# Audio tower: decay convolution, attention and routed experts over a batch

A Trainium2 kernel in raw Bass, and a series of changes to it. Each change is traced through the code, then its result is given.

The attention phase is a software pipeline over steps b from -3 to B, in which one step mixes a new batch element, normalises and projects another (`front`), takes score maxima for a third, attends a fourth and finishes a fifth. Sixteen dense products per step pass in one fixed order through two PSUM banks, `bank_dense`: the tensor engine fills a bank, the scalar engine often takes its F32R high part, and the vector engine takes the remainder, with `dense_done`, `dense_hi` and `dense_read` counting. Most operands are kept as hi and lo parts, and three of the four part products are summed; `q_rows` and `k_rows` hold these parts in strips of 64 partitions, with the row maxima in rows `ROWS` and `ROWS + 1` of the `q_rows` strips. The Pool engine masks probabilities, joins the head strips and multiplies by the reciprocal sums. The expert phase runs a second pipeline with its own banks, in which `normed_T`, `router` and `comb_T` share `bank_prep` and order between engines is made by explicit semaphore counts.

## The inputs

The reference program's inputs, by name, type and shape:

~~~text
x: float32 [32, 375, 256]
L0_tok_Wv: float32 [256, 256]
L0_tok_bv: float32 [256]
L0_tok_Wo: float32 [256, 256]
L0_tok_bo: float32 [256]
L0_tok_decay_w: float32 [32]
L0_attn_wq: float32 [256, 256]
L0_attn_bq: float32 [256]
L0_attn_wk: float32 [256, 256]
L0_attn_bk: float32 [256]
L0_attn_wv: float32 [256, 256]
L0_attn_bv: float32 [256]
L0_attn_wo: float32 [256, 256]
L0_attn_bo: float32 [256]
L0_ffn_router_w: float32 [256, 16]
L0_ffn_wg_r: float32 [16, 256, 64]
L0_ffn_wu_r: float32 [16, 256, 64]
L0_ffn_wd_r: float32 [16, 64, 256]
L0_ffn_wg_s: float32 [2, 256, 128]
L0_ffn_wu_s: float32 [2, 256, 128]
L0_ffn_wd_s: float32 [2, 128, 256]
~~~

## The kernel

This version passes the check below. Parts that the changes do not touch are left out, as marked.

~~~python
from contextlib import ExitStack
import concourse.bass as bass
from concourse import mybir
F32 = mybir.dt.float32
F32R = mybir.dt.float32r
BF16 = mybir.dt.bfloat16
U32 = mybir.dt.uint32
ALU = mybir.AluOpType
ACT = mybir.ActivationFunctionType
AX = mybir.AxisListType
P = 128
BANK = 512
EPS = 1e-5
MASKED = -3.0e38
class Shapes:
    def __init__(self, x, decay_w, wg_r, wg_s):
        self.B, self.S_in, self.D = x.shape
        self.TAPS = decay_w.shape[0]
        self.S = self.S_in + 1
        self.KC = self.D // P
        self.H = 16
        self.HD = self.D // self.H
# ... lines 23 to 31 left out
def wait_alone(eng, semaphore, value, passed):
    eng.wait_ge(semaphore, value)
    eng.sem_inc(passed, 1)
class ExpertWeights:
    def __init__(self, sh, sb, sem, router_w, wg_r, wu_r, wd_r, wg_s, wu_s, wd_s):
        self.sh = sh
        C = sh.RC + sh.NS
# ... lines 39 to 45 left out
    def load(self, eng, name):
        sh, RC, C = self.sh, self.sh.RC, self.sh.RC + self.sh.NS
        router_w, wg_r, wu_r, wd_r, wg_s, wu_s, wd_s = self.sources
        def one(dst, src):
            eng.dma_start(dst, src).then_inc(self.loaded[name], 16)
        if name in ("gate", "up"):
            raw_, routed, common = (self.gate, wg_r, wg_s) if name == "gate" else (self.up, wu_r, wu_s)
            for k in range(2):
                for e2 in range(2):
                    one(raw_[:, k, 0:RC, sh.MR * e2:sh.MR * (e2 + 1)],
                        routed.rearrange("(c e) (k p) m -> e k p c m", e=2, k=2)[e2, k])
                one(raw_[:, k, RC:C, :], common.rearrange("n (k p) m -> k p n m", k=2)[k])
        elif name == "down":
            one(self.down[:, 0:RC, :], wd_r.rearrange("(c e) m d -> (e m) c d", e=2))
            one(self.down[:, RC:C, :], wd_s.rearrange("n m d -> m n d"))
        else:
            one(self.router[:, :, :], router_w.rearrange("(k p) e -> p k e", k=2))
def attention_phase(nc, sem, sh, front, experts, h2_dram, x, tok_Wv, tok_bv, tok_Wo, tok_bo, decay_w,
                    wq, bq, wk, bk, wv, bv, wo, bo):
    S, D, NT, T, B = sh.S, sh.D, sh.NT, sh.T, sh.B
    BAND = P + sh.TAPS
    GROUPS, UNITS = 4, 7
    CUT = [S - P * t for t in range(NT)]
    OFF = [0, CUT[0], CUT[0] + CUT[1]]
    PW = sum(CUT)
    ROWS = 3 * sh.HD
    with ExitStack() as ctx:
        def sb(name, shape, dt=F32):
            return ctx.enter_context(nc.sbuf_tensor(name, shape, dt))
        bank = [ctx.enter_context(nc.psum_tensor(f"bank{i}", [P, BANK], F32)) for i in range(8)]
# ... lines 76 to 160 left out
        taps_dram = nc.dram_tensor("taps_row", [1, P + BAND], F32, kind="Internal").ap()
# ... lines 162 to 165 left out
        with nc.Block() as block:
# ... lines 167 to 181 left out
            MIX_LOADS, QKV_LOADS, LATE_LOADS = 16 * 6, 16 * 5, 16 * 3
# ... lines 183 to 298 left out
        FIRST, LAST = -3, B
        LOOP_FROM, LOOPS = 1, (B - 6) // 2
        DENSE = 16
# ... lines 302 to 319 left out
            def at(self, stage_shift, per, c):
                return (self.b + stage_shift) * per + c + self.i * (2 * per)
            def turn(self, stage_shift, per=1, c=0):
                n = self.b + stage_shift
                return (n // 2) * per + c + self.i * per
            def product(self, name):
                k = self.dense[name]
                return k % 2, k + self.i * (2 * DENSE)
            def read_before(self, name):
                names = self.names(self.real - 1)
                return self.first - len(names) + names.index(name) + 1 + self.i * (2 * DENSE)
        def run_steps(eng, step_fn):
            at = 0
            for b in range(FIRST, LOOP_FROM):
                s = Step(b, 0, at)
                step_fn(s)
                at = s.after
            with eng.Fori(0, LOOPS) as i:
                for b in (LOOP_FROM, LOOP_FROM + 1):
                    s = Step(b, i, at)
                    assert s.after - at == DENSE
                    step_fn(s)
                    at = s.after
            for b in range(LOOP_FROM + 2, LAST - 2 * (LOOPS - 1) + 1):
                s = Step(b, LOOPS - 1, at)
                step_fn(s)
                at = s.after
        assert LOOP_FROM + 2 * LOOPS + 2 < B
        MAX_UNITS = [(0, (0, 1, 2, 3)), (1, (0, 1)), (1, (2, 3)), (2, (0,)), (2, (1,)), (2, (2,)), (2, (3,))]
        EXP_UNITS = [(0, (0,)), (0, (1,)), (0, (2,)), (0, (3,)), (1, (0, 1)), (1, (2, 3)), (2, (0, 1, 2, 3))]
        KEYS_OF = [P, 2 * P, S]
        with nc.Block() as block:
            @block.tensor
            def _(eng):
# ... lines 354 to 372 left out
                def conv(st, j):
                    if j == 0:
                        eng.wait_ge(x_loaded[(st.b + 1) % 2], st.turn(3, 32, 32))
                    ps = open_bank(st, f"conv{j}")
                    xs = x_in[(st.b + 1) % 2]
                    for t in range(NT):
                        n = min(BAND, S - t * P)
                        kk = sh.T_in[t]
                        last = eng.matmul(ps[:, t * P:t * P + n], xs[0:kk, t, j * P:(j + 1) * P],
                                          band[0:kk, 0:n], start=(t == 0), stop=(t == NT - 1),
                                          skip_group_check=True)
                    close(last)
                def by_token(st, name, tiles, lhs, rhs):
# ... lines 386 to 391 left out
                    close(last)
                def hid_rows(st, n):
                    if n == 0:
                        eng.wait_ge(dense_read, st.read_before("conv1"))
                    by_token(st, f"hid{n}", [(0, 1), (2,)][n], mixed, w_mix)
                def normed_T(st, j):
                    ps = open_bank(st, f"nT{j}")
                    if j == 0:
                        eng.wait_ge(normed_done, st.at(2, NT, NT))
                    for t in range(NT):
                        last = eng.transpose(ps[:, t * P:t * P + T[t]], normed[0:T[t], t, j * P:(j + 1) * P],
                                             ident[0:T[t], 0:T[t]])
                    close(last)
                def query_key(st, name, j, w):
                    ps = open_bank(st, f"{name}{j}")
                    if name == "q" and j == 0:
                        par, k = st.product("nT1")
                        eng.wait_ge(dense_read, k + 1)
                    src = nT[st.b % 2]
                    close(split_product(ps[:, 0:S], [([w[0][:, k, j * P:(j + 1) * P], w[1][:, k, j * P:(j + 1) * P]],
                                                      [src[0][:, k, :], src[1][:, k, :]]) for k in range(2)]))
                def values(st, n):
                    by_token(st, f"val{n}", [(0, 1), (2,)][n], nT[(st.b + 1) % 2], w_v)
                def out_rows_(st, n):
                    if n == 0:
                        eng.wait_ge(attn_done, st.at(-1, 2, 2))
                    ps = open_bank(st, f"out{n}")
                    for m, t in enumerate([(0, 1), (2,)][n]):
                        for k in range(2):
                            last = eng.matmul(ps[0:T[t], m * D:(m + 1) * D], attnT[:, k, t * P:t * P + T[t]],
                                              w_o[:, k, :], start=(m == 0 and k == 0), stop=(k == 1),
                                              skip_group_check=True)
                    close(last)
                def max_T(st, half, shift):
                    ps = open_bank(st, f"maxT{half}")
                    eng.wait_ge(max_taken, st.at(shift, GROUPS * UNITS, 2 * UNITS * (half + 1)))
                    for t in range(NT):
                        last = eng.transpose(ps[0:8, t * P:t * P + T[t]], neg_max[0:T[t], t, half, :],
                                             ident[0:T[t], 0:T[t]])
                    close(last)
                def scores_for_max(st, g, u):
                    n = g * UNITS + u
                    par = n % 2
                    if u == 0 and g % 2 == 0:
                        eng.wait_ge(rows_loaded[(st.b + 1) % 2][g // 2], st.turn(1, 224, 224))
                    if not (st.b + 1 == 0 and isinstance(st.i, int) and n < 2):
                        eng.wait_ge(max_taken, st.at(1, GROUPS * UNITS, n - 1))
                    ps = bank_max[par]
                    t, heads = MAX_UNITS[u]
                    q, k = q_rows[(st.b + 1) % 2], k_rows[(st.b + 1) % 2]
                    w = KEYS_OF[t]
                    c = g % 2
                    for m, j in enumerate(heads):
                        slot = 4 * (g // 2) + j
                        eng.matmul(ps[0:T[t], m * w:(m + 1) * w],
                                   q[64 * c:64 * c + 64, slot, t * P:t * P + T[t]],
                                   k[64 * c:64 * c + 64, slot, 0:w], start=(m == 0), stop=False,
                                   skip_group_check=True)
                    d = T[t]
                    dst = ps[0:d, 0:len(heads) * w].rearrange("q (m w) -> q m w", w=w)[:, :, t * P:t * P + d]
                    eng.matmul(dst, ident_bf[0:d, 0:d], causal[0:d, 0:len(heads), 0:d], start=False, stop=True,
                               skip_group_check=True).then_inc(max_scores, 1)
                def scores_for_exp(st, g, u):
                    n = g * UNITS + u
                    par = n % 2
                    if u == 0 and g % 2 == 0:
                        eng.wait_ge(max_loaded[st.b % 2][g // 2], st.turn(0, 64, 64))
                    if not (st.b == 0 and isinstance(st.i, int) and n < 2):
                        eng.wait_ge(exp_done, st.at(0, GROUPS * UNITS, n - 1))
# ... lines 461 to 472 left out
                def products_with_values(st, g, shift, t):
# ... lines 474 to 477 left out
                    if t == 0 and not (st.b == 0 and isinstance(st.i, int) and g < 2):
                        eng.wait_ge(odd_kept if e else even_kept, st.at(shift, 2, g // 2))
                    eng.wait_ge(probs_masked, st.at(shift, GROUPS * NT, g * NT + t + 1))
                    kk = T[t]
# ... lines 482 to 489 left out
                def step(st):
                    for n in range(GROUPS * UNITS):
                        g, u = divmod(n, UNITS)
                        if st.maxima:
                            scores_for_max(st, g, u)
                        if st.attend:
                            scores_for_exp(st, g, u)
                        if st.front and n in (1, 2):
                            hid_rows(st, n - 1)
                        if n == 3 and st.attend:
                            max_T(st, 1, 0)
                        if 2 <= u < 2 + NT:
                            if g == 0 and st.finish:
                                products_with_values(st, 3, -1, u - 2)
                            if g > 0 and st.attend:
                                products_with_values(st, g - 1, 0, u - 2)
                        if st.maxima and n in (5, 26):
                            values(st, (5, 26).index(n))
                        if st.front and n in (7, 8):
                            normed_T(st, n - 7)
                        if st.front and n in (10, 11):
                            query_key(st, "q", n - 10, w_q)
                        if st.front and n in (12, 13):
                            query_key(st, "k", n - 12, w_k)
                        if n == 16 and st.maxima:
                            max_T(st, 0, 1)
                        if st.finish and n in (18, 19):
                            out_rows_(st, n - 18)
                        if st.mix and n in (23, 24):
                            conv(st, n - 23)
                run_steps(eng, step)
            @block.scalar
            def _(eng):
                def take_hi(st, name, dst, rows=P, bias=None):
                    par, k = st.product(name)
                    eng.wait_ge(dense_done, k + 1)
                    src = bank_dense[par][0:rows, 0:S]
                    if bias is None:
                        ins = eng.activation(dst, src, ACT.Copy)
                    else:
                        ins = eng.activation(dst, src, ACT.Identity, bias=bias)
                    ins.then_inc(dense_hi, 1)
                def keep(st, g, shift):
                    half, e = divmod(g, 2)
                    if not (isinstance(st.i, int) and st.b + shift == 0 and half == 0):
                        eng.wait_ge(joined, st.at(shift, 2, half))
                    eng.wait_ge(pv_done, st.at(shift, GROUPS, g + 1))
                    eng.activation(sum_of[e][:, :], bank_pv[e][:, 0:S], ACT.Copy, scale=strip_half[:, 1 - e:2 - e])
                    eng.activation(attn_of[e][:, :], bank_pv[e][:, 0:S], ACT.Copy, scale=strip_half[:, e:e + 1])\
                        .then_inc(odd_kept if e else even_kept, 1)
                def exps(st, g, u):
                    n = g * UNITS + u
# ... lines 542 to 550 left out
                def step(st):
                    for n in range(GROUPS * UNITS):
# ... lines 553 to 561 left out
                        if n in (12, 19, 26) and st.attend:
                            keep(st, (12, 19, 26).index(n), 0)
                        if st.front and n in (10, 11):
                            if n == 10:
                                if not (isinstance(st.i, int) and st.b == -2):
                                    for h in range(2):
                                        eng.wait_ge(rows_loaded[(st.b + 1) % 2][h], st.turn(1, 224, 224))
                            take_hi(st, f"q{n - 10}", q_flat[0][:, n - 10, :], bias=bias_q[:, n - 10:n - 9])
                        if st.front and n in (12, 13):
                            take_hi(st, f"k{n - 12}", k_flat[0][:, n - 12, :], bias=bias_k[:, n - 12:n - 11])
                        if n == 16 and st.maxima:
                            take_hi(st, "maxT0", maxT[0][0:8, 0, :], 8)
                        if st.mix and n in (23, 24):
                            take_hi(st, f"conv{n - 23}", mixed[0][:, n - 23, :])
                run_steps(eng, step)
            @block.vector
            def _(eng):
                HALF_1_AT, HALF_0_AT = (10, 12, 13, 14, 15), (22, 23, 25, 26, 27)
                HI = ["maxT1", "nT0", "nT1", "q0", "q1", "k0", "k1", "maxT0", "conv0", "conv1"]
                def take_lo(st, name, dst, hi, rows=P, bias=None):
                    par, k = st.product(name)
                    eng.wait_ge(dense_hi, st.hi_at + [m for m in HI if m in st.dense].index(name) + 1)
                    src = bank_dense[par][0:rows, 0:S]
                    if bias is None:
                        ins = eng.tensor_tensor(dst, src, hi.bitcast(F32), ALU.subtract)
                    else:
                        ins = eng.scalar_tensor_tensor(out=dst, in0=src, scalar=bias, in1=hi.bitcast(F32),
                                                       op0=ALU.add, op1=ALU.subtract)
                    ins.then_inc(dense_read, 1)
                def maxima(st, g, u):
                    n = g * UNITS + u
                    eng.wait_ge(max_scores, st.at(1, GROUPS * UNITS, n + 1))
                    t, heads = MAX_UNITS[u]
                    hf, e = g // 2, g % 2
                    w = KEYS_OF[t]
                    src = bank_max[n % 2][0:T[t], 0:len(heads) * w].rearrange("q (m w) -> q m w", w=w)
                    first = 4 * e + heads[0]
                    dst = neg_max[0:T[t], t, hf, first:first + len(heads)]
                    eng.tensor_reduce(dst, src, AX.X, ALU.max, negate=True).then_inc(max_taken, 1)
                def hid_out(st, n):
                    par, k = st.product(f"hid{n}")
                    if n == 0 and not (isinstance(st.i, int) and st.b < 0):
                        eng.wait_ge(resid_done, st.at(0, NT, NT))
                    eng.wait_ge(dense_done, k + 1)
                    for m, t in enumerate([(0, 1), (2,)][n]):
                        last = eng.tensor_tensor(hid[st.b % 2][0:T[t], t, :], bank_dense[par][0:T[t], m * D:(m + 1) * D],
                                                 bias_mix[0:T[t], :], ALU.add)
                    last.then_inc(dense_read, 1)
                def norm_stats(st):
                    _, k = st.product("hid1")
                    eng.wait_ge(dense_read, k + 1)
                    for t in range(NT):
                        eng.bn_stats(stats[0:T[t], t, :], hid[st.b % 2][0:T[t], t, :]).then_inc(s_stats, 1)
                    for t in range(NT):
                        wait_alone(eng, s_stats, st.at(2, NT, t + 1), passed_dve)
                        eng.bn_aggr(moments[0:T[t], t, :], stats[0:T[t], t, :]).then_inc(moments_done, 1)
                def norm(st):
                    eng.wait_ge(rstd_done, st.at(2, 1, 1))
                    for t in range(NT):
                        eng.tensor_scalar(normed[0:T[t], t, :], hid[st.b % 2][0:T[t], t, :],
                                          moments[0:T[t], t, 0:1], rstd[0:T[t], t:t + 1],
                                          ALU.subtract, ALU.mult).then_inc(normed_done, 1)
                def values(st, n):
# ... lines 625 to 631 left out
                    last.then_inc(dense_read, 1)
                def out_sum(st, n):
                    if n == 0:
                        eng.wait_ge(resid_done, st.at(-1, NT, NT))
                        if not (isinstance(st.i, int) and st.b - 1 < 2):
                            eng.wait_ge(stored[(st.b - 1) % 2], st.turn(-3, 32, 32))
                    par, k = st.product(f"out{n}")
                    eng.wait_ge(dense_done, k + 1)
                    for m, t in enumerate([(0, 1), (2,)][n]):
                        last = eng.tensor_tensor(out_rows[(st.b - 1) % 2][0:T[t], t, :],
                                          bank_dense[par][0:T[t], m * D:(m + 1) * D],
                                          resid[(st.b - 1) % 2][0:T[t], t, :], ALU.add)
                    last.then_inc(dense_read, 1)
                def gather_sums(st, half, shift, piece):
                    if piece == 0:
                        wait_alone(eng, joined, st.at(shift, 2, half + 1), passed_dve)
                        eng.stream_shuffle(sums[:, :], sums_swapped[:, :], [(i + 16) % 32 for i in range(32)])\
                            .then_inc(sums_ready, 1)
                    else:
                        if piece == 1:
                            eng.wait_ge(sums_ready, st.at(shift, 2, half + 1))
                        cols = slice((piece - 1) * (S // 4), piece * (S // 4))
                        eng.reciprocal(recip[:, cols], sums[:, cols]).then_inc(recip_done, 1)
                def step(st):
                    for n in range(GROUPS * UNITS):
                        g, u = divmod(n, UNITS)
                        if st.maxima:
                            maxima(st, g, u)
                        if st.front and n in (2, 3):
                            hid_out(st, n - 2)
                            if n == 3:
                                norm_stats(st)
                        if n == 4 and st.attend:
                            take_lo(st, "maxT1", maxT[1][0:8, 1, :], maxT[0][0:8, 1, :], 8)
                        if n == 5 and st.front:
                            norm(st)
                        if st.finish and n in HALF_1_AT:
                            gather_sums(st, 1, -1, HALF_1_AT.index(n))
                        if st.maxima and n in (6, 27):
                            values(st, (6, 27).index(n))
                        if st.front and n in (8, 9):
                            j = n - 8
                            take_lo(st, f"nT{j}", nT[st.b % 2][1][:, j, :], nT[st.b % 2][0][:, j, :])
                        if st.front and n in (11, 12):
                            j = n - 11
                            take_lo(st, f"q{j}", q_flat[1][:, j, :], q_flat[0][:, j, :], bias=bias_q[:, j:j + 1])
                        if st.front and n in (13, 14):
                            j = n - 13
                            take_lo(st, f"k{j}", k_flat[1][:, j, :], k_flat[0][:, j, :], bias=bias_k[:, j:j + 1])
                        if n == 17 and st.maxima:
                            take_lo(st, "maxT0", maxT[1][0:8, 0, :], maxT[0][0:8, 0, :], 8)
                        if st.attend and n in HALF_0_AT:
                            gather_sums(st, 0, 0, HALF_0_AT.index(n))
                        if st.finish and n in (19, 20):
                            out_sum(st, n - 19)
                        if st.mix and n in (24, 25):
                            j = n - 24
                            take_lo(st, f"conv{j}", mixed[1][:, j, :], mixed[0][:, j, :])
                hi_count = [0]
                FULL_HI = len(HI)
                def counted(st):
# ... lines 693 to 697 left out
            def _(eng):
# ... lines 699 to 705 left out
                def norm_scale(st):
                    wait_alone(eng, moments_done, st.at(2, NT, NT), passed_pool)
                    eng.tensor_scalar(var_eps[:, :], moments[:, :, 1], EPS, None, ALU.add).then_inc(var_done, 1)
                    eng.wait_ge(var_done, st.at(2, 1, 1))
                    eng.tensor_tensor(rstd[:, :], var_eps[:, :], minus_half[:, :], ALU.pow).then_inc(rstd_done, 1)
                def normalise(st, half, shift):
                    if shift == 0:
                        if st.finish:
                            _, k = st.product("out1")
                            eng.wait_ge(dense_read, k + 1)
                    elif 0 <= st.real - 2:
                        eng.wait_ge(dense_read, st.read_before("out1"))
                    eng.wait_ge(joined, st.at(shift, 2, half + 1))
                    eng.wait_ge(recip_done, st.at(shift, 8, 4 * half + 4))
                    eng.tensor_tensor(attnT[:, half, :], attn_raw[:, :], recip[:, :], ALU.mult).then_inc(attn_done, 1)
                def join(st, half, shift):
                    if not (isinstance(st.i, int) and st.b + shift == 0 and half == 0):
                        eng.wait_ge(sums_ready, st.at(shift, 2, half))
                        eng.wait_ge(attn_done, st.at(shift, 2, half))
                    eng.wait_ge(even_kept, st.at(shift, 2, half + 1))
                    eng.wait_ge(odd_kept, st.at(shift, 2, half + 1))
                    eng.tensor_tensor(attn_raw[:, :], attn_of[0][:, :], attn_of[1][:, :], ALU.add)
                    eng.tensor_tensor(sums_swapped[:, :], sum_of[0][:, :], sum_of[1][:, :], ALU.add)\
                        .then_inc(joined, 1)
                def residual(st):
                    par = (st.b + 1) % 2
                    eng.wait_ge(dense_read, st.read_before("hid1"))
                    if st.finish:
                        _, k = st.product("out1")
                        eng.wait_ge(dense_read, k + 1)
                    for t in range(NT):
                        eng.tensor_tensor(resid[par][0:T[t], t, :], hid[par][0:T[t], t, :],
                                          bias_o[0:T[t], :], ALU.add).then_inc(resid_done, 1)
                def step(st):
                    if st.front:
                        norm_scale(st)
                    for g in range(GROUPS):
                        if st.attend:
                            for t in range(NT):
                                mask(st, g, t)
                        if g == 0 and st.finish:
                            join(st, 1, -1)
                        if g == 1 and st.finish:
                            normalise(st, 1, -1)
                        if g == 2 and st.attend:
                            join(st, 0, 0)
                        if g == 2 and st.maxima:
                            residual(st)
                    if st.attend:
                        normalise(st, 0, 0)
                run_steps(eng, step)
            @block.sync
            def _(eng):
# ... lines 759 to 772 left out
                def rows(st, half):
# ... lines 774 to 779 left out
                    for flat, dst, order in ((q_flat, q_rows, (0, 0, 1)), (k_flat, k_rows, (0, 1, 0))):
                        for c in range(2):
                            for n, part in enumerate(order):
                                eng.dma_start(dst[par][64 * c + 16 * n:64 * c + 16 * n + 16, 4 * half:4 * half + 4, :]
                                              .bitcast(F32),
                                              flat[part][64 * half:64 * half + 64, c, :].bitcast(F32)
                                              ).then_inc(rows_loaded[par][half], 16)
                    for c in range(2):
                        at, slots = 64 * c + ROWS, slice(4 * half, 4 * half + 4)
                        eng.dma_start(q_rows[par][at:at + 2, slots, :].bitcast(F32),
                                      q_rows[par][at + 2:at + 4, slots, :].bitcast(F32)
                                      ).then_inc(rows_loaded[par][half], 16)
                def max_rows(st, half, shift):
                    par = (st.b + shift) % 2
                    _, k = st.product(f"maxT{half}")
                    eng.wait_ge(dense_read, k + 1)
                    for c in range(2):
                        for part in range(2):
                            row_ = 64 * c + ROWS + part
                            eng.dma_start(q_rows[par][row_:row_ + 1, 4 * half:4 * half + 4, :].bitcast(F32),
                                          maxT[part][4 * c:4 * c + 4, half, :].bitcast(F32)).then_inc(max_loaded[par][half], 16)
                def load_experts(st):
                    for h in range(2):
                        eng.wait_ge(rows_loaded[st.b % 2][h], st.turn(0, 224, 224))
                    eng.wait_ge(dense_read, st.read_before("val1"))
                    for name in ("router", "gate", "up", "down"):
                        experts.load(eng, name)
                def store(st):
                    n = st.b - 1 + 2 * st.i
                    par = (st.b - 1) % 2
# ... lines 810 to 833 left out
def expert_phase(nc, sem, sh, experts, h2_dram, out):
    S, D, NT, T, B, E = sh.S, sh.D, sh.NT, sh.T, sh.B, sh.E
    RC = sh.RC
    C = RC + sh.NS
    RING = 4
    TILES = [(0, 1), (2,)]
    FULL = P * (NT - 1)
    with ExitStack() as ctx:
        def sb(name, shape, dt=F32):
            return ctx.enter_context(nc.sbuf_tensor(name, shape, dt))
        bank = [ctx.enter_context(nc.psum_tensor(f"ebank{i}", [P, BANK], F32)) for i in range(8)]
        bank_gate, bank_up, bank_y, bank_prep = bank[0:2], bank[2:4], bank[4:6], bank[6:8]
        ident = sb("e_ident", [P, P])
        minus_half = sb("e_minus_half", [P, NT])
        expert_no = sb("expert_no", [P, NT, E])
        w_gate = [sb(f"w_gate_{s}", [P, 2, C, P], F32R) for s in ("hi", "lo")]
        w_up = [sb(f"w_up_{s}", [P, 2, C, P], F32R) for s in ("hi", "lo")]
        w_down = [sb(f"w_down_{s}", [P, C, D], F32R) for s in ("hi", "lo")]
        w_router = [sb(f"w_router_{s}", [P, 2, E], F32R) for s in ("hi", "lo")]
        h2 = [sb(f"h2_{p}", [P, NT, D]) for p in range(2)]
        y_rows = [sb(f"y_rows{p}", [P, NT, D]) for p in range(2)]
        normed = sb("e_normed", [P, NT, D])
        stats = sb("e_stats", [P, NT, 6])
        moments = sb("e_moments", [P, NT, 2])
        var_eps = sb("e_var_eps", [P, NT])
# ... lines 859 to 880 left out
        comb_dram = [nc.dram_tensor(f"comb_dram{p}", [E, S], F32, kind="Internal").ap() for p in range(2)]
# ... lines 882 to 906 left out
        hi_done = sem("hi_done")
        lo_done = sem("lo_done")
        down_done = sem("down_done")
        h2_kept = sem("h2_kept")
        y_read = sem("y_read")
        SPLIT_AT = {0: 0, 2: 1, 4: 2, 9: 3}
        SPLIT = [("router", experts.router, w_router), ("gate", experts.gate, w_gate), ("up", experts.up, w_up),
                 ("down", experts.down, w_down)]
        LOOPS = (B - 2) // 2
        class Step:
            def __init__(self, n, i):
                self.n, self.i = n, i
                real = n + 2 * i if isinstance(i, int) else n
# ... lines 920 to 923 left out
            def at(self, shift, per, c):
                return (self.n + shift) * per + c + self.i * (2 * per)
            def turn(self, shift, per, c=0):
                return ((self.n + shift) // 2) * per + c + self.i * per
            def early(self, n):
                return isinstance(self.i, int) and self.i == 0 and self.n < n
        def run_steps(eng, step_fn):
            step_fn(Step(-1, 0))
            step_fn(Step(0, 0))
            step_fn(Step(1, 0))
            with eng.Fori(1, LOOPS - 1) as i:
                step_fn(Step(0, i))
                step_fn(Step(1, i))
            for i in (LOOPS - 1, LOOPS):
                step_fn(Step(0, i))
                step_fn(Step(1, i))
            step_fn(Step(2, LOOPS))
        ROUTE = 13
# ... lines 942 to 945 left out
        with nc.Block() as block:
            @block.tensor
            def _(eng):
                eng.wait_ge(e_consts, 1)
                def split3(out, pairs, first):
                    terms = [(a[i], m[j]) for a, m in pairs for i, j in ((0, 0), (0, 1), (1, 0))]
                    for n, (a, m) in enumerate(terms):
# ... lines 953 to 955 left out
                def open_prep(st, c):
                    if not (st.n == -1 and c < 2):
                        eng.wait_ge(prep_read, st.at(1, 4, c - 1))
                def normed_T(st):
                    for j in range(2):
                        open_prep(st, j)
                        if j == 0:
                            eng.wait_ge(e_normed_done, st.at(1, NT, NT))
                        for t in range(NT):
                            last = eng.transpose(bank_prep[j][:, t * P:t * P + T[t]],
                                                 normed[0:T[t], t, j * P:(j + 1) * P], ident[0:T[t], 0:T[t]])
                        last.then_inc(prep_done, 1)
                def router(st):
                    if st.n == -1:
                        eng.wait_ge(split_lo, 1)
                    eng.wait_ge(prep_read, st.at(1, 4, 2))
                    src = nT[(st.n + 1) % 2]
                    for t in range(NT):
                        tok = slice(t * P, t * P + T[t])
                        last = split3(bank_prep[0][0:T[t], t * E:(t + 1) * E],
                                      [([src[0][:, k, tok], src[1][:, k, tok]],
                                        [w_router[0][:, k, :], w_router[1][:, k, :]]) for k in range(2)], t == 0)
                    last.then_inc(prep_done, 1)
                def comb_T(st):
                    open_prep(st, 3)
                    eng.wait_ge(route, st.at(1, ROUTE, ROUTE))
                    for t in range(NT):
                        last = eng.transpose(bank_prep[1][0:E, t * P:t * P + T[t]], comb[0:T[t], t, :],
                                             ident[0:T[t], 0:T[t]])
                    last.then_inc(prep_done, 1)
                def gate_up(st, c):
# ... lines 987 to 989 left out
                    for n, (w, ps, done) in enumerate(((w_gate, bank_gate, gate_done), (w_up, bank_up, up_done))):
                        if st.early(1) and c == 0:
                            eng.wait_ge(split_lo, 2 + n)
                        split3(ps[c % 2][:, 0:S], [([w[0][:, k, weights_of(c), :], w[1][:, k, weights_of(c), :]],
                                                    [src[0][:, k, :], src[1][:, k, :]]) for k in range(2)],
                               True).then_inc(done, 1)
                def down(st, shift, c):
                    if c == 0 and shift == 0:
# ... lines 998 to 1009 left out
                                          c == 0 and m == 0)
                    last.then_inc(down_done, 1)
                def step(st):
                    for c in range(C):
                        if st.experts:
                            gate_up(st, c)
                        if c >= 2 and st.experts:
                            down(st, 0, c - 2)
                        if c < 2 and st.finish:
                            down(st, -1, C - 2 + c)
                        if st.prep:
                            if c == 3:
                                normed_T(st)
                            if c == 5:
                                router(st)
                            if c == 8:
                                comb_T(st)
                run_steps(eng, step)
            @block.scalar
            def _(eng):
                def tanh_of(st, c):
                    if not (st.early(1) and c < 2):
# ... lines 1032 to 1035 left out
                def hi_of(st, shift, c):
# ... lines 1037 to 1041 left out
                    else:
                        eng.wait_ge(weighted_done, st.at(shift, RC, c - sh.NS + 1))
                        src = weighted[c % 2]
                    eng.activation(ring(hid_hi, st.n + shift, c)[:, :], src[:, :], ACT.Copy).then_inc(hi_done, 1)
                def keep_h2(st):
                    par = (st.n + 1) % 2
                    eng.wait_ge(h2_loaded[par], st.turn(1, 32, 32))
                    if not st.early(1):
                        eng.wait_ge(y_stored[par], st.turn(-1, 32, 32))
                    eng.activation(y_rows[par][:, 0:NT - 1, :], h2[par][:, 0:NT - 1, :], ACT.Copy)
                    eng.activation(y_rows[par][0:T[-1], NT - 1, :], h2[par][0:T[-1], NT - 1, :], ACT.Copy)\
                        .then_inc(h2_kept, 1)
                def split(n):
                    name, full, (hi, lo) = SPLIT[n]
                    eng.wait_ge(experts.loaded[name], experts.LOADS[name])
                    eng.activation(hi[:], full[:], ACT.Copy).then_inc(split_hi, 1)
                def step(st):
                    for c in range(C):
# ... lines 1060 to 1080 left out
            def _(eng):
# ... lines 1082 to 1094 left out
                def norm_stats(st):
                    par = (st.n + 1) % 2
                    eng.wait_ge(h2_loaded[par], st.turn(1, 32, 32))
                    for t in range(NT):
                        eng.bn_stats(stats[0:T[t], t, :], h2[par][0:T[t], t, :]).then_inc(e_stats_done, 1)
                    for t in range(NT):
                        wait_alone(eng, e_stats_done, st.at(1, NT, t + 1), passed_dve)
                        eng.bn_aggr(moments[0:T[t], t, :], stats[0:T[t], t, :]).then_inc(e_moments_done, 1)
                def norm(st):
                    eng.wait_ge(e_rstd_done, st.at(1, 1, 1))
                    for t in range(NT):
                        eng.tensor_scalar(normed[0:T[t], t, :], h2[(st.n + 1) % 2][0:T[t], t, :],
                                          moments[0:T[t], t, 0:1], rstd[0:T[t], t:t + 1],
                                          ALU.subtract, ALU.mult).then_inc(e_normed_done, 1)
                def routing(st, part):
                    count = [0]
                    def link(ins):
                        ins.then_inc(route, 1)
                        count[0] += 1
                        wait_alone(eng, route, st.at(1, ROUTE, part[1] + count[0]), passed_dve)
                    if part[0] == 0:
                        eng.wait_ge(prep_done, st.at(1, 4, 3))
                        eng.tensor_copy(logits[:, 0:NT - 1, :],
                                        bank_prep[0][:, 0:(NT - 1) * E].rearrange("p (t e) -> p t e", e=E))
                        eng.tensor_copy(logits[0:T[-1], NT - 1, :], bank_prep[0][0:T[-1], (NT - 1) * E:NT * E])\
                            .then_inc(prep_read, 1)
                        wait_alone(eng, prep_read, st.at(1, 4, 3), passed_dve)
                        for t in range(NT):
                            ins = eng.max(top[:, t, :], logits[:, t, :])
                        link(ins)
                        for t in range(NT):
                            ins = eng.max_index(top_no[:, t, :], top[:, t, :], logits[:, t, :])
# ... lines 1127 to 1161 left out
                def split(n):
                    name, full, (hi, lo) = SPLIT[n]
                    eng.wait_ge(split_hi, n + 1)
                    eng.tensor_tensor(lo[:], full[:], hi[:].bitcast(F32), ALU.subtract).then_inc(split_lo, 1)
                eng.wait_ge(e_consts, 1)
                def step(st):
                    for c in range(C):
# ... lines 1169 to 1178 left out
                        if st.prep:
# ... lines 1180 to 1183 left out
                            if c == 3:
                                for j in range(2):
                                    eng.wait_ge(nT_hi_done, st.at(1, 2, j + 1))
                                    dst = nT[(st.n + 1) % 2]
                                    eng.tensor_tensor(dst[1][:, j, :], bank_prep[j][:, 0:S],
                                                      dst[0][:, j, :].bitcast(F32), ALU.subtract)\
                                        .then_inc(prep_read, 1)
                            if c == 5:
                                routing(st, (0, 0))
# ... lines 1193 to 1264 left out
def audio_tower(nc, x, tok_Wv, tok_bv, tok_Wo, tok_bo, decay_w, wq, bq, wk, bk, wv, bv, wo, bo,
                router_w, wg_r, wu_r, wd_r, wg_s, wu_s, wd_s, out):
    sh = Shapes(x, decay_w, wg_r, wg_s)
    h2_dram = nc.dram_tensor("h2_dram", [sh.B, sh.S, sh.D], F32, kind="Internal").ap()
    with ExitStack() as ctx:
        def sem(name):
            return ctx.enter_context(nc.semaphore(name))
        def sb(name, shape, dt=F32):
            return ctx.enter_context(nc.sbuf_tensor(name, shape, dt))
        with ExitStack() as first_use:
            front = [[first_use.enter_context(nc.sbuf_tensor(f"{name}_{part}", [P, 2, sh.S], F32R))
# ... lines 1276 to 1280 left out
_INS = ['x', 'L0_tok_Wv', 'L0_tok_bv', 'L0_tok_Wo', 'L0_tok_bo', 'L0_tok_decay_w', 'L0_attn_wq', 'L0_attn_bq',
        'L0_attn_wk', 'L0_attn_bk', 'L0_attn_wv', 'L0_attn_bv', 'L0_attn_wo', 'L0_attn_bo', 'L0_ffn_router_w',
        'L0_ffn_wg_r', 'L0_ffn_wu_r', 'L0_ffn_wd_r', 'L0_ffn_wg_s', 'L0_ffn_wu_s', 'L0_ffn_wd_s']
def kernel(**inputs):
# ... lines 1285 to 1290 left out
    for name in _INS:
        a = _np.ascontiguousarray(inputs[name])
        arrays[f"in_{name}_dram"] = a
        args.append(nc.dram_tensor(f"in_{name}_dram", a.shape, _mybir.dt.from_np(a.dtype), kind="ExternalInput").ap())
    batch, tokens, dim = inputs["x"].shape
    out = nc.dram_tensor("out_0_dram", (batch, tokens + 1, dim), F32, kind="ExternalOutput").ap()
# ... lines 1297 to 1300 left out
~~~

## The check

Each version is built for the chip and then run in the instruction-level simulator with its race detector on. The run must end, and the outputs must be finite and agree with the reference within bounds. A version can fail by a data race (a PSUM bank conflict among them), a semaphore race, a deadlock, NaN or inf, wrong values, a read of memory that it has not written, or a refusal by the build. The simulator fills memory that was never written with NaN and refuses most reads of bytes that still belong to an earlier tile.

## Change 1, to the kernel above

~~~diff
--- before.py
+++ after.py
@@ -494,8 +494,8 @@
                             scores_for_max(st, g, u)
                         if st.attend:
                             scores_for_exp(st, g, u)
-                        if st.front and n in (1, 2):
-                            hid_rows(st, n - 1)
+                        if st.front and n in (0, 1):
+                            hid_rows(st, n)
                         if n == 3 and st.attend:
                             max_T(st, 1, 0)
                         if 2 <= u < 2 + NT:
@@ -509,12 +509,12 @@
                             normed_T(st, n - 7)
                         if st.front and n in (10, 11):
                             query_key(st, "q", n - 10, w_q)
-                        if st.front and n in (12, 13):
-                            query_key(st, "k", n - 12, w_k)
+                        if st.front and n in (13, 14):
+                            query_key(st, "k", n - 13, w_k)
                         if n == 16 and st.maxima:
                             max_T(st, 0, 1)
-                        if st.finish and n in (18, 19):
-                            out_rows_(st, n - 18)
+                        if st.finish and n in (20, 21):
+                            out_rows_(st, n - 20)
                         if st.mix and n in (23, 24):
                             conv(st, n - 23)
                 run_steps(eng, step)
@@ -567,8 +567,8 @@
                                     for h in range(2):
                                         eng.wait_ge(rows_loaded[(st.b + 1) % 2][h], st.turn(1, 224, 224))
                             take_hi(st, f"q{n - 10}", q_flat[0][:, n - 10, :], bias=bias_q[:, n - 10:n - 9])
-                        if st.front and n in (12, 13):
-                            take_hi(st, f"k{n - 12}", k_flat[0][:, n - 12, :], bias=bias_k[:, n - 12:n - 11])
+                        if st.front and n in (13, 14):
+                            take_hi(st, f"k{n - 13}", k_flat[0][:, n - 13, :], bias=bias_k[:, n - 13:n - 12])
                         if n == 16 and st.maxima:
                             take_hi(st, "maxT0", maxT[0][0:8, 0, :], 8)
                         if st.mix and n in (23, 24):
@@ -657,13 +657,13 @@
                         g, u = divmod(n, UNITS)
                         if st.maxima:
                             maxima(st, g, u)
-                        if st.front and n in (2, 3):
-                            hid_out(st, n - 2)
-                            if n == 3:
+                        if st.front and n in (1, 2):
+                            hid_out(st, n - 1)
+                            if n == 2:
                                 norm_stats(st)
                         if n == 4 and st.attend:
                             take_lo(st, "maxT1", maxT[1][0:8, 1, :], maxT[0][0:8, 1, :], 8)
-                        if n == 5 and st.front:
+                        if n == 4 and st.front:
                             norm(st)
                         if st.finish and n in HALF_1_AT:
                             gather_sums(st, 1, -1, HALF_1_AT.index(n))
@@ -675,15 +675,15 @@
                         if st.front and n in (11, 12):
                             j = n - 11
                             take_lo(st, f"q{j}", q_flat[1][:, j, :], q_flat[0][:, j, :], bias=bias_q[:, j:j + 1])
-                        if st.front and n in (13, 14):
-                            j = n - 13
+                        if st.front and n in (14, 15):
+                            j = n - 14
                             take_lo(st, f"k{j}", k_flat[1][:, j, :], k_flat[0][:, j, :], bias=bias_k[:, j:j + 1])
                         if n == 17 and st.maxima:
                             take_lo(st, "maxT0", maxT[1][0:8, 0, :], maxT[0][0:8, 0, :], 8)
                         if st.attend and n in HALF_0_AT:
                             gather_sums(st, 0, 0, HALF_0_AT.index(n))
-                        if st.finish and n in (19, 20):
-                            out_sum(st, n - 19)
+                        if st.finish and n in (21, 22):
+                            out_sum(st, n - 21)
                         if st.mix and n in (24, 25):
                             j = n - 24
                             take_lo(st, f"conv{j}", mixed[1][:, j, :], mixed[0][:, j, :])
@@ -1013,6 +1013,8 @@
                     for c in range(C):
                         if st.experts:
                             gate_up(st, c)
+                        if st.early(1) and st.n == 0 and c == 1:
+                            comb_T(Step(-1, 0))
                         if c >= 2 and st.experts:
                             down(st, 0, c - 2)
                         if c < 2 and st.finish:
@@ -1022,7 +1024,7 @@
                                 normed_T(st)
                             if c == 5:
                                 router(st)
-                            if c == 8:
+                            if c == 8 and st.n >= 0:
                                 comb_T(st)
                 run_steps(eng, step)
             @block.scalar
@@ -1114,10 +1116,10 @@
                         wait_alone(eng, route, st.at(1, ROUTE, part[1] + count[0]), passed_dve)
                     if part[0] == 0:
                         eng.wait_ge(prep_done, st.at(1, 4, 3))
-                        eng.tensor_copy(logits[:, 0:NT - 1, :],
-                                        bank_prep[0][:, 0:(NT - 1) * E].rearrange("p (t e) -> p t e", e=E))
-                        eng.tensor_copy(logits[0:T[-1], NT - 1, :], bank_prep[0][0:T[-1], (NT - 1) * E:NT * E])\
-                            .then_inc(prep_read, 1)
+                        for t in range(NT):
+                            both = bank_prep[0][0:T[t], 2 * E * t:2 * E * (t + 1)].rearrange("p (a e) -> p e a", a=2)
+                            last = eng.tensor_reduce(logits[0:T[t], t, :], both, AX.X, ALU.add)
+                        last.then_inc(prep_read, 1)
                         wait_alone(eng, prep_read, st.at(1, 4, 3), passed_dve)
                         for t in range(NT):
                             ins = eng.max(top[:, t, :], logits[:, t, :])
~~~

The change shifts several dense products to neighbouring units, issues the first `comb_T` inside the next step, and forms `logits` by summing two column halves of `bank_prep[0]` per token tile. Two things are to be checked: whether `comb_T(Step(-1, 0))` keeps the order in which `prep_done` and `prep_read` are counted, and whether `router` writes every `bank_prep[0]` column that `routing` sums, in that layout.

For `Step(-1, 0)`, `open_prep(st, 3)` awaits `prep_read` at `st.at(1, 4, 2)`, which is 2, and `comb_T` awaits `route` at 13. `normed_T` raises `prep_done` to 2, `router` to 3, and this transpose to 4. It is issued at `c == 1` of step 0, ahead of that step's `normed_T` at `c == 3`, which counts 5 and 6. The test `st.early(1) and st.n == 0` adds one call and `st.n >= 0` drops one, so the order of the counts holds.

`router` closes each tile in `bank_prep[0][0:T[t], t * E:(t + 1) * E]`, where `split3` has already added all three part products. With NT = 3 it writes columns 0 to 3E. `routing` now reads `2 * E * t:2 * E * (t + 1)` and adds the two halves.

Tile 0 therefore gets its own logits plus tile 1's. Tile 1 gets tile 2's plus columns 3E to 4E, and tile 2 gets columns 4E to 6E. Columns from 3E up hold no router output; `normed_T` used this bank before. `eng.max` and `eng.max_index` choose experts from these sums, so the outputs are wrong.

Verdict: it gives wrong values.

Result: the version gave wrong values.

~~~text
output 0 (32, 376, 256): relative error 6.276e-01 (under 2e-2 is asked for); farthest at (31, 370, 93): 0.1524362415075302 for -1.9650323390960693
~~~

## Change 2, to the kernel above

~~~diff
--- before.py
+++ after.py
@@ -494,8 +494,8 @@
                             scores_for_max(st, g, u)
                         if st.attend:
                             scores_for_exp(st, g, u)
-                        if st.front and n in (1, 2):
-                            hid_rows(st, n - 1)
+                        if st.front and n in (0, 1):
+                            hid_rows(st, n)
                         if n == 3 and st.attend:
                             max_T(st, 1, 0)
                         if 2 <= u < 2 + NT:
@@ -509,12 +509,12 @@
                             normed_T(st, n - 7)
                         if st.front and n in (10, 11):
                             query_key(st, "q", n - 10, w_q)
-                        if st.front and n in (12, 13):
-                            query_key(st, "k", n - 12, w_k)
+                        if st.front and n in (13, 14):
+                            query_key(st, "k", n - 13, w_k)
                         if n == 16 and st.maxima:
                             max_T(st, 0, 1)
-                        if st.finish and n in (18, 19):
-                            out_rows_(st, n - 18)
+                        if st.finish and n in (20, 21):
+                            out_rows_(st, n - 20)
                         if st.mix and n in (23, 24):
                             conv(st, n - 23)
                 run_steps(eng, step)
@@ -567,8 +567,8 @@
                                     for h in range(2):
                                         eng.wait_ge(rows_loaded[(st.b + 1) % 2][h], st.turn(1, 224, 224))
                             take_hi(st, f"q{n - 10}", q_flat[0][:, n - 10, :], bias=bias_q[:, n - 10:n - 9])
-                        if st.front and n in (12, 13):
-                            take_hi(st, f"k{n - 12}", k_flat[0][:, n - 12, :], bias=bias_k[:, n - 12:n - 11])
+                        if st.front and n in (13, 14):
+                            take_hi(st, f"k{n - 13}", k_flat[0][:, n - 13, :], bias=bias_k[:, n - 13:n - 12])
                         if n == 16 and st.maxima:
                             take_hi(st, "maxT0", maxT[0][0:8, 0, :], 8)
                         if st.mix and n in (23, 24):
@@ -657,13 +657,13 @@
                         g, u = divmod(n, UNITS)
                         if st.maxima:
                             maxima(st, g, u)
-                        if st.front and n in (2, 3):
-                            hid_out(st, n - 2)
-                            if n == 3:
+                        if st.front and n in (1, 2):
+                            hid_out(st, n - 1)
+                            if n == 2:
                                 norm_stats(st)
                         if n == 4 and st.attend:
                             take_lo(st, "maxT1", maxT[1][0:8, 1, :], maxT[0][0:8, 1, :], 8)
-                        if n == 5 and st.front:
+                        if n == 4 and st.front:
                             norm(st)
                         if st.finish and n in HALF_1_AT:
                             gather_sums(st, 1, -1, HALF_1_AT.index(n))
@@ -675,15 +675,15 @@
                         if st.front and n in (11, 12):
                             j = n - 11
                             take_lo(st, f"q{j}", q_flat[1][:, j, :], q_flat[0][:, j, :], bias=bias_q[:, j:j + 1])
-                        if st.front and n in (13, 14):
-                            j = n - 13
+                        if st.front and n in (14, 15):
+                            j = n - 14
                             take_lo(st, f"k{j}", k_flat[1][:, j, :], k_flat[0][:, j, :], bias=bias_k[:, j:j + 1])
                         if n == 17 and st.maxima:
                             take_lo(st, "maxT0", maxT[1][0:8, 0, :], maxT[0][0:8, 0, :], 8)
                         if st.attend and n in HALF_0_AT:
                             gather_sums(st, 0, 0, HALF_0_AT.index(n))
-                        if st.finish and n in (19, 20):
-                            out_sum(st, n - 19)
+                        if st.finish and n in (21, 22):
+                            out_sum(st, n - 21)
                         if st.mix and n in (24, 25):
                             j = n - 24
                             take_lo(st, f"conv{j}", mixed[1][:, j, :], mixed[0][:, j, :])
@@ -849,7 +849,7 @@
         w_gate = [sb(f"w_gate_{s}", [P, 2, C, P], F32R) for s in ("hi", "lo")]
         w_up = [sb(f"w_up_{s}", [P, 2, C, P], F32R) for s in ("hi", "lo")]
         w_down = [sb(f"w_down_{s}", [P, C, D], F32R) for s in ("hi", "lo")]
-        w_router = [sb(f"w_router_{s}", [P, 2, E], F32R) for s in ("hi", "lo")]
+        w_router = sb("w_router", [P, 2, 2, E], F32R)
         h2 = [sb(f"h2_{p}", [P, NT, D]) for p in range(2)]
         y_rows = [sb(f"y_rows{p}", [P, NT, D]) for p in range(2)]
         normed = sb("e_normed", [P, NT, D])
@@ -910,7 +910,7 @@
         h2_kept = sem("h2_kept")
         y_read = sem("y_read")
         SPLIT_AT = {0: 0, 2: 1, 4: 2, 9: 3}
-        SPLIT = [("router", experts.router, w_router), ("gate", experts.gate, w_gate), ("up", experts.up, w_up),
+        SPLIT = [("router", experts.router, (w_router[:, :, 0, :], w_router[:, :, 1, :])), ("gate", experts.gate, w_gate), ("up", experts.up, w_up),
                  ("down", experts.down, w_down)]
         LOOPS = (B - 2) // 2
         class Step:
@@ -972,9 +972,13 @@
                     src = nT[(st.n + 1) % 2]
                     for t in range(NT):
                         tok = slice(t * P, t * P + T[t])
-                        last = split3(bank_prep[0][0:T[t], t * E:(t + 1) * E],
-                                      [([src[0][:, k, tok], src[1][:, k, tok]],
-                                        [w_router[0][:, k, :], w_router[1][:, k, :]]) for k in range(2)], t == 0)
+                        for k in range(2):
+                            eng.matmul(bank_prep[0][0:T[t], 2 * E * t:2 * E * (t + 1)], src[0][:, k, tok],
+                                       w_router[:, k, :, :].rearrange("p a e -> p (a e)"),
+                                       start=(t == 0 and k == 0), stop=False, skip_group_check=True)
+                            last = eng.matmul(bank_prep[0][0:T[t], 2 * E * t:2 * E * t + E], src[1][:, k, tok],
+                                              w_router[:, k, 0, :], start=False, stop=(k == 1),
+                                              skip_group_check=True)
                     last.then_inc(prep_done, 1)
                 def comb_T(st):
                     open_prep(st, 3)
~~~

The change shifts several dense products to neighbouring units, packs both parts of `w_router` into one buffer, and has `router` write two column groups per token tile. Two things are to be checked: whether the columns of `bank_prep[0]` that `routing` copies into `logits` hold each tile's complete sums, and whether the shifted products follow one order of `bank_dense` use on all engines.

For each tile, `router` first multiplies `src[0]` by both weight parts into columns `2 * E * t:2 * E * (t + 1)`, then adds `src[1]` times the hi weights into the first E of them. A tile's logits are thus spread over two groups of E columns, and tiles lie 2E apart. `routing` still copies `bank_prep[0][:, 0:(NT - 1) * E]` with tiles E apart, and columns `(NT - 1) * E:NT * E` for the last.

Tile 0 gets columns 0 to E, without its lo-weight term. Tile 1 gets columns E to 2E, which are tile 0's tokens times the small remainder `full - hi` of the weights. Tile 2 gets columns 2E to 3E, which belong to tile 1. Its own sums, from 4E, are not copied.

The shifted products keep one order: the tensor engine issues hid, maxT1, val0, nT, q, k, maxT0, out, conv, val1, the vector engine reads them in that order, and the scalar engine's shifted k parts stay between q and maxT0. That place holds. The logits do not, so tokens are routed by other tokens' scores and the outputs are wrong.

Verdict: it gives wrong values.

Result: the version gave wrong values.

~~~text
output 0 (32, 376, 256): relative error 5.426e-01 (under 2e-2 is asked for); farthest at (23, 249, 6): -0.13969005644321442 for 1.9268553256988525
~~~

## Change 3, to the kernel above

~~~diff
--- before.py
+++ after.py
@@ -433,7 +433,7 @@
                     n = g * UNITS + u
                     par = n % 2
                     if u == 0 and g % 2 == 0:
-                        eng.wait_ge(rows_loaded[(st.b + 1) % 2][g // 2], st.turn(1, 224, 224))
+                        eng.wait_ge(rows_loaded[(st.b + 1) % 2][g // 2], st.turn(1, 192, 192))
                     if not (st.b + 1 == 0 and isinstance(st.i, int) and n < 2):
                         eng.wait_ge(max_taken, st.at(1, GROUPS * UNITS, n - 1))
                     ps = bank_max[par]
@@ -444,8 +444,8 @@
                     for m, j in enumerate(heads):
                         slot = 4 * (g // 2) + j
                         eng.matmul(ps[0:T[t], m * w:(m + 1) * w],
-                                   q[64 * c:64 * c + 64, slot, t * P:t * P + T[t]],
-                                   k[64 * c:64 * c + 64, slot, 0:w], start=(m == 0), stop=False,
+                                   q[64 * c:64 * c + ROWS, slot, t * P:t * P + T[t]],
+                                   k[64 * c:64 * c + ROWS, slot, 0:w], start=(m == 0), stop=False,
                                    skip_group_check=True)
                     d = T[t]
                     dst = ps[0:d, 0:len(heads) * w].rearrange("q (m w) -> q m w", w=w)[:, :, t * P:t * P + d]
@@ -565,7 +565,7 @@
                             if n == 10:
                                 if not (isinstance(st.i, int) and st.b == -2):
                                     for h in range(2):
-                                        eng.wait_ge(rows_loaded[(st.b + 1) % 2][h], st.turn(1, 224, 224))
+                                        eng.wait_ge(rows_loaded[(st.b + 1) % 2][h], st.turn(1, 192, 192))
                             take_hi(st, f"q{n - 10}", q_flat[0][:, n - 10, :], bias=bias_q[:, n - 10:n - 9])
                         if st.front and n in (12, 13):
                             take_hi(st, f"k{n - 12}", k_flat[0][:, n - 12, :], bias=bias_k[:, n - 12:n - 11])
@@ -715,13 +715,11 @@
                             eng.wait_ge(dense_read, k + 1)
                     elif 0 <= st.real - 2:
                         eng.wait_ge(dense_read, st.read_before("out1"))
-                    eng.wait_ge(joined, st.at(shift, 2, half + 1))
                     eng.wait_ge(recip_done, st.at(shift, 8, 4 * half + 4))
                     eng.tensor_tensor(attnT[:, half, :], attn_raw[:, :], recip[:, :], ALU.mult).then_inc(attn_done, 1)
                 def join(st, half, shift):
                     if not (isinstance(st.i, int) and st.b + shift == 0 and half == 0):
                         eng.wait_ge(sums_ready, st.at(shift, 2, half))
-                        eng.wait_ge(attn_done, st.at(shift, 2, half))
                     eng.wait_ge(even_kept, st.at(shift, 2, half + 1))
                     eng.wait_ge(odd_kept, st.at(shift, 2, half + 1))
                     eng.tensor_tensor(attn_raw[:, :], attn_of[0][:, :], attn_of[1][:, :], ALU.add)
@@ -784,11 +782,6 @@
                                               .bitcast(F32),
                                               flat[part][64 * half:64 * half + 64, c, :].bitcast(F32)
                                               ).then_inc(rows_loaded[par][half], 16)
-                    for c in range(2):
-                        at, slots = 64 * c + ROWS, slice(4 * half, 4 * half + 4)
-                        eng.dma_start(q_rows[par][at:at + 2, slots, :].bitcast(F32),
-                                      q_rows[par][at + 2:at + 4, slots, :].bitcast(F32)
-                                      ).then_inc(rows_loaded[par][half], 16)
                 def max_rows(st, half, shift):
                     par = (st.b + shift) % 2
                     _, k = st.product(f"maxT{half}")
@@ -800,7 +793,7 @@
                                           maxT[part][4 * c:4 * c + 4, half, :].bitcast(F32)).then_inc(max_loaded[par][half], 16)
                 def load_experts(st):
                     for h in range(2):
-                        eng.wait_ge(rows_loaded[st.b % 2][h], st.turn(0, 224, 224))
+                        eng.wait_ge(rows_loaded[st.b % 2][h], st.turn(0, 192, 192))
                     eng.wait_ge(dense_read, st.read_before("val1"))
                     for name in ("router", "gate", "up", "down"):
                         experts.load(eng, name)
~~~

The change drops the copies inside `q_rows`, contracts `scores_for_max` over `ROWS` rows, lowers `rows_loaded` waits to 192, and removes the `joined` wait in `normalise` and the `attn_done` wait in `join`. Two things are to be checked: whether the first `ROWS` rows carry every term of the maxima, and whether `join` overwrites `attn_raw` only after the previous `normalise` has read it.

`rows` fills three parts of 16 rows, q in order (0, 0, 1) and k in order (0, 1, 0): hi·hi, hi·lo and lo·hi. That is `ROWS` = 48 rows. `max_rows` writes only rows 48 and 49, which the maxima must not include. Twelve copies of 16 give the 192 awaited, so this place holds.

`normalise(st, 0, 0)` is Pool's last act in a step, right after the last `mask` of group 3. The next writer of `attn_raw` is `join(st, 1, -1)` in the following step. Its `sums_ready` wait names the half-0 shuffle, which precedes that read. Its `even_kept` and `odd_kept` waits lead through `pv_done` to `probs_masked`, hence to that last mask, one instruction short of the read.

While `st.front` is on, the `var_done` wait in `norm_scale` covers the gap. Front works on element b + 2, so at b = B - 2 it is off while `st.finish` is on, and the write races with the read. A chip would be unharmed: by the Trainium skill's GPSIMD Engine Reference, each core finishes its share before starting its next instruction, on its own partitions. The race detector still requires a wait that covers the read, or an explicit drain, between the two.

Verdict: it fails with a data race.

Result: the version failed with a data race.

~~~text
RaceCondition: Single-core race (core 0)
WRITE(attn_raw) without proper synchronization with prior op READ(attn_raw) which is Pool instruction #713, but this WRITE is only synchronized with Pool instructions through #712.
Prior Instruction I-6067 :  PL TensorTensor wait:S[recip_done]>=236 out=[dt.float32@attnT_set:[[752, 128], [1, 376]]] in=[dt.float32@attn_raw_set:[[376, 128], [1, 376]], dt.float32@recip_set:[[376, 128], [1, 376]]] op=AluOpType.mult  update:S[attn_done]++1
Current Instruction I-6080 :  PL TensorTensor wait:S[odd_kept]>=60 out=[dt.float32@attn_raw_set:[[376, 128], [1, 376]]] in=[dt.float32@attn_of_even_set:[[376, 128], [1, 376]], dt.float32@attn_of_odd_set:[[376, 128], [1, 376]]] op=AluOpType.add 
~~~

## Change 4, to the kernel above

~~~diff
--- before.py
+++ after.py
@@ -433,7 +433,7 @@
                     n = g * UNITS + u
                     par = n % 2
                     if u == 0 and g % 2 == 0:
-                        eng.wait_ge(rows_loaded[(st.b + 1) % 2][g // 2], st.turn(1, 224, 224))
+                        eng.wait_ge(rows_loaded[(st.b + 1) % 2][g // 2], st.turn(1, 192, 192))
                     if not (st.b + 1 == 0 and isinstance(st.i, int) and n < 2):
                         eng.wait_ge(max_taken, st.at(1, GROUPS * UNITS, n - 1))
                     ps = bank_max[par]
@@ -444,8 +444,8 @@
                     for m, j in enumerate(heads):
                         slot = 4 * (g // 2) + j
                         eng.matmul(ps[0:T[t], m * w:(m + 1) * w],
-                                   q[64 * c:64 * c + 64, slot, t * P:t * P + T[t]],
-                                   k[64 * c:64 * c + 64, slot, 0:w], start=(m == 0), stop=False,
+                                   q[64 * c:64 * c + ROWS, slot, t * P:t * P + T[t]],
+                                   k[64 * c:64 * c + ROWS, slot, 0:w], start=(m == 0), stop=False,
                                    skip_group_check=True)
                     d = T[t]
                     dst = ps[0:d, 0:len(heads) * w].rearrange("q (m w) -> q m w", w=w)[:, :, t * P:t * P + d]
@@ -565,7 +565,7 @@
                             if n == 10:
                                 if not (isinstance(st.i, int) and st.b == -2):
                                     for h in range(2):
-                                        eng.wait_ge(rows_loaded[(st.b + 1) % 2][h], st.turn(1, 224, 224))
+                                        eng.wait_ge(rows_loaded[(st.b + 1) % 2][h], st.turn(1, 192, 192))
                             take_hi(st, f"q{n - 10}", q_flat[0][:, n - 10, :], bias=bias_q[:, n - 10:n - 9])
                         if st.front and n in (12, 13):
                             take_hi(st, f"k{n - 12}", k_flat[0][:, n - 12, :], bias=bias_k[:, n - 12:n - 11])
@@ -715,7 +715,6 @@
                             eng.wait_ge(dense_read, k + 1)
                     elif 0 <= st.real - 2:
                         eng.wait_ge(dense_read, st.read_before("out1"))
-                    eng.wait_ge(joined, st.at(shift, 2, half + 1))
                     eng.wait_ge(recip_done, st.at(shift, 8, 4 * half + 4))
                     eng.tensor_tensor(attnT[:, half, :], attn_raw[:, :], recip[:, :], ALU.mult).then_inc(attn_done, 1)
                 def join(st, half, shift):
@@ -784,11 +783,6 @@
                                               .bitcast(F32),
                                               flat[part][64 * half:64 * half + 64, c, :].bitcast(F32)
                                               ).then_inc(rows_loaded[par][half], 16)
-                    for c in range(2):
-                        at, slots = 64 * c + ROWS, slice(4 * half, 4 * half + 4)
-                        eng.dma_start(q_rows[par][at:at + 2, slots, :].bitcast(F32),
-                                      q_rows[par][at + 2:at + 4, slots, :].bitcast(F32)
-                                      ).then_inc(rows_loaded[par][half], 16)
                 def max_rows(st, half, shift):
                     par = (st.b + shift) % 2
                     _, k = st.product(f"maxT{half}")
@@ -800,7 +794,7 @@
                                           maxT[part][4 * c:4 * c + 4, half, :].bitcast(F32)).then_inc(max_loaded[par][half], 16)
                 def load_experts(st):
                     for h in range(2):
-                        eng.wait_ge(rows_loaded[st.b % 2][h], st.turn(0, 224, 224))
+                        eng.wait_ge(rows_loaded[st.b % 2][h], st.turn(0, 192, 192))
                     eng.wait_ge(dense_read, st.read_before("val1"))
                     for name in ("router", "gate", "up", "down"):
                         experts.load(eng, name)
~~~

The change drops the copies inside `q_rows`, contracts `scores_for_max` over `ROWS` rows, lowers `rows_loaded` waits to 192, and removes the `joined` wait in `normalise`. Two things are to be checked: whether the `recip_done` wait orders the read of `attn_raw` in `normalise` after its write in `join`, and whether rows from `ROWS` up in `q_rows` are right when `scores_for_exp` reads them.

`join` writes `attn_raw`, then `sums_swapped`, and only the second raises `joined`. The Trainium skill's GPSIMD Engine Reference says that each core finishes its share before the next instruction and that completion needs all eight cores, so `joined` covers both writes. In `gather_sums`, piece 0 awaits `joined` before the shuffle, piece 1 awaits `sums_ready`, and four reciprocals raise `recip_done`. For element 0 the waits are `joined` 1 and then `recip_done` 4, for half 1 they are 2 and 8. The reciprocal count thus implies the join. The opposite order, read before overwrite, stays with the `attn_done` wait in `join`.

In each strip `max_rows` writes rows 48 and 49, from 4 copies of 16 per half. `scores_for_exp` awaits `max_loaded` at 64 per turn, so it meets fresh maxima. They overwrite element b - 2's only after `max_T`'s product was read, and that product follows the older score matmuls; matmuls complete in program order by the Trainium skill's TensorE: Matmul & The Clock Gate. `scores_for_max` reads 48 rows, all three part products, after 12 × 16 = 192.

Verdict: it passes the check.

Result: the version passed the check.
